# Regrouping the two-half row-maximum pieces of the attention ring: one head and two query tiles per PSUM bank, with matching ACT, DVE and PE code

A Trainium2 kernel in raw Bass, reviewed for correctness before it was run.

## The reference

~~~python
import numpy as np
import jax
import jax.numpy as jnp
def _softmax(x, axis=-1):
    return jax.nn.softmax(x, axis=axis)
def _gelu(x):
    return jax.nn.gelu(x, approximate=True)
def _silu(x):
    return jax.nn.silu(x)
def _sigmoid(x):
    return jax.nn.sigmoid(x)
def _layernorm(x, axis=-1, eps=1e-05):
    m = jnp.mean(x, axis=axis, keepdims=True)
    v = jnp.var(x, axis=axis, keepdims=True)
    return (x - m) / jnp.sqrt(v + eps)
def _scatter_add(tgt, idx, src, axis=0):
    return tgt.at[idx].add(src)
def _segment_sum(src, seg, n):
    return jax.ops.segment_sum(src, seg, n)
kernel_name = 'mk_adaln_d1_jaxref_r8_5e3a0b'
def setup_inputs(seed: int=0):
    np.random.seed(seed)
    _w = jnp.asarray
    def _L0_attn_setup():
        import jax, jax.numpy as jnp
        import numpy as np
        D_MODEL = 128
        N_HEADS = 16
        D_K = D_MODEL // N_HEADS
        THETA = 10000.0
        MAX_SEQ = 256
        def _trunc_normal(key, shape, std):
            return jnp.clip(jax.random.normal(key, shape) * std, -3 * std, 3 * std).astype(jnp.float32)
        def _rope(x, positions):
            d = x.shape[-1]
            inv_freq = THETA ** (-2.0 * jnp.arange(0, d // 2, dtype=jnp.float32) / d)
            angles = positions.astype(jnp.float32)[:, None] * inv_freq[None, :]
            cos, sin = (jnp.cos(angles), jnp.sin(angles))
            xp = x.reshape(x.shape[:-1] + (d // 2, 2))
            x_even, x_odd = (xp[..., 0], xp[..., 1])
            out_even = x_even * cos - x_odd * sin
            out_odd = x_even * sin + x_odd * cos
            return jnp.stack((out_even, out_odd), axis=-1).reshape(x.shape)
        key = jax.random.key(seed)
        kx, kq, kk, kv, ko = jax.random.split(key, 5)
        std = np.sqrt(2.0 / (D_MODEL + D_MODEL))
        x = jax.random.normal(kx, (2, 256, D_MODEL), dtype=jnp.float32)
        W_q = _trunc_normal(kq, (D_MODEL, D_MODEL), std)
        W_k = _trunc_normal(kk, (D_MODEL, D_MODEL), std)
        W_v = _trunc_normal(kv, (D_MODEL, D_MODEL), std)
        W_o = _trunc_normal(ko, (D_MODEL, D_MODEL), std)
        return {'x': x, 'W_q': W_q, 'W_k': W_k, 'W_v': W_v, 'W_o': W_o}
    _L0_attn_in = _L0_attn_setup()
    def _L0_ffn_setup():
        import jax, jax.numpy as jnp
        import numpy as np
        H, I, E_ROUTED, TOP_K = (128, 352, 7, 2)
        B, S = (4, 256)
        def _expert(h, g, u, d):
            return jnp.einsum('...i,hi->...h', jax.nn.silu(h @ g.T) * (h @ u.T), d)
        key = jax.random.key(seed)
        ks = jax.random.split(key, 10)
        sc = 0.02
        return {'x': jax.random.normal(ks[0], (B, S, H), dtype=jnp.float32), 'sg': jax.random.normal(ks[1], (I, H), dtype=jnp.float32) * sc, 'su': jax.random.normal(ks[2], (I, H), dtype=jnp.float32) * sc, 'sd': jax.random.normal(ks[3], (H, I), dtype=jnp.float32) * sc, 'rg': jax.random.normal(ks[4], (E_ROUTED, I, H), dtype=jnp.float32) * sc, 'ru': jax.random.normal(ks[5], (E_ROUTED, I, H), dtype=jnp.float32) * sc, 'rd': jax.random.normal(ks[6], (E_ROUTED, H, I), dtype=jnp.float32) * sc, 'wr': jax.random.normal(ks[7], (E_ROUTED, H), dtype=jnp.float32) * sc, 'rb': jnp.zeros((E_ROUTED,), dtype=jnp.float32)}
    _L0_ffn_in = _L0_ffn_setup()
    _L0_c = _w((lambda *s: np.random.randn(*s).astype(np.float32) * 0.05)(4, 128))
    _L0_wmod = _w((lambda *s: np.random.randn(*s).astype(np.float32) * 0.05)(128, 6 * 128) * 128 ** (-0.5))
    _d = {'L0_attn_x': _L0_attn_in['x'], 'L0_attn_W_q': _L0_attn_in['W_q'], 'L0_attn_W_k': _L0_attn_in['W_k'], 'L0_attn_W_v': _L0_attn_in['W_v'], 'L0_attn_W_o': _L0_attn_in['W_o'], 'L0_ffn_sg': _L0_ffn_in['sg'], 'L0_ffn_su': _L0_ffn_in['su'], 'L0_ffn_sd': _L0_ffn_in['sd'], 'L0_ffn_rg': _L0_ffn_in['rg'], 'L0_ffn_ru': _L0_ffn_in['ru'], 'L0_ffn_rd': _L0_ffn_in['rd'], 'L0_ffn_wr': _L0_ffn_in['wr'], 'L0_ffn_rb': _L0_ffn_in['rb'], 'L0_c': _L0_c, 'L0_wmod': _L0_wmod}
    _x0 = _d['L0_attn_x']
    _d['L0_attn_x'] = jax.random.normal(jax.random.fold_in(jax.random.key(seed), 1), (4, 1024, 128), dtype=_x0.dtype)
    del _x0
    return _d
def reference(L0_attn_x, L0_attn_W_q, L0_attn_W_k, L0_attn_W_v, L0_attn_W_o, L0_ffn_sg, L0_ffn_su, L0_ffn_sd, L0_ffn_rg, L0_ffn_ru, L0_ffn_rd, L0_ffn_wr, L0_ffn_rb, L0_c, L0_wmod):
    def _L0_attn_ref(x, W_q, W_k, W_v, W_o):
        import jax, jax.numpy as jnp
        import numpy as np
        D_MODEL = 128
        N_HEADS = 16
        D_K = D_MODEL // N_HEADS
        THETA = 10000.0
        MAX_SEQ = 256
        def _trunc_normal(key, shape, std):
            return jnp.clip(jax.random.normal(key, shape) * std, -3 * std, 3 * std).astype(jnp.float32)
        def _rope(x, positions):
            d = x.shape[-1]
            inv_freq = THETA ** (-2.0 * jnp.arange(0, d // 2, dtype=jnp.float32) / d)
            angles = positions.astype(jnp.float32)[:, None] * inv_freq[None, :]
            cos, sin = (jnp.cos(angles), jnp.sin(angles))
            xp = x.reshape(x.shape[:-1] + (d // 2, 2))
            x_even, x_odd = (xp[..., 0], xp[..., 1])
            out_even = x_even * cos - x_odd * sin
            out_odd = x_even * sin + x_odd * cos
            return jnp.stack((out_even, out_odd), axis=-1).reshape(x.shape)
        b, s, _ = x.shape
        def split_heads(t):
            return t.reshape(b, s, N_HEADS, D_K).transpose(0, 2, 1, 3)
        Q = split_heads(x @ W_q.T)
        K = split_heads(x @ W_k.T)
        V = split_heads(x @ W_v.T)
        pos = jnp.arange(s)
        Q = _rope(Q, pos)
        K = _rope(K, pos)
        score = jnp.einsum('bnqd,bnkd->bnqk', Q, K) / jnp.sqrt(jnp.float32(D_K))
        causal = jnp.triu(jnp.ones((s, s), dtype=bool), k=1)
        score = jnp.where(causal[None, None], -jnp.inf, score)
        attn = jax.nn.softmax(score, axis=-1)
        out = jnp.einsum('bnqk,bnkd->bnqd', attn, V)
        out = out.transpose(0, 2, 1, 3).reshape(b, s, D_MODEL)
        return out @ W_o.T
    def _L0_ffn_ref(x, sg, su, sd, rg, ru, rd, wr, rb):
        import jax, jax.numpy as jnp
        import numpy as np
        H, I, E_ROUTED, TOP_K = (128, 352, 7, 2)
        B, S = (4, 256)
        def _expert(h, g, u, d):
            return jnp.einsum('...i,hi->...h', jax.nn.silu(h @ g.T) * (h @ u.T), d)
        shared_out = _expert(x, sg, su, sd)
        logits = x @ wr.T + rb
        probs = jax.nn.softmax(logits, axis=-1)
        scores, idx = jax.lax.top_k(probs, TOP_K)
        scores = scores / scores.sum(axis=-1, keepdims=True)
        w = jnp.sum(scores[..., None] * jax.nn.one_hot(idx, E_ROUTED, dtype=x.dtype), axis=-2)
        out = shared_out
        for e in range(E_ROUTED):
            out = out + w[..., e:e + 1] * _expert(x, rg[e], ru[e], rd[e])
        return out
    x = L0_attn_x
    mod = (_silu(L0_c) @ L0_wmod).reshape(L0_c.shape[0], 6, 1, -1)
    sa, ca, ga, sb, cb, gb = (mod[:, 0], mod[:, 1], mod[:, 2], mod[:, 3], mod[:, 4], mod[:, 5])
    ga = (2 * (ga >= 0) - 1) * jnp.maximum(jnp.abs(ga), 0.25)
    gb = (2 * (gb >= 0) - 1) * jnp.maximum(jnp.abs(gb), 0.25)
    h = _layernorm(x, axis=-1) * (1 + ca) + sa
    x = x + ga * _L0_attn_ref(h, L0_attn_W_q, L0_attn_W_k, L0_attn_W_v, L0_attn_W_o)
    h = _layernorm(x, axis=-1) * (1 + cb) + sb
    x = x + gb * _L0_ffn_ref(h, L0_ffn_sg, L0_ffn_su, L0_ffn_sd, L0_ffn_rg, L0_ffn_ru, L0_ffn_rd, L0_ffn_wr, L0_ffn_rb)
    return x
_drawn_inputs = setup_inputs
def setup_inputs(seed=0):
    import zlib
    import numpy as np
    out = dict(_drawn_inputs(seed))
    spreads = {'L0_ffn_rb': (0.0, 0.8)}
    factors = {'L0_ffn_sg': 8.0,
     'L0_ffn_su': 8.0,
     'L0_ffn_sd': 8.0,
     'L0_ffn_rg': 8.0,
     'L0_ffn_ru': 8.0,
     'L0_ffn_rd': 8.0,
     'L0_ffn_wr': 8.0}
    for name, (base, spread) in spreads.items():
        noise = np.random.default_rng([zlib.crc32(name.encode()), seed]).standard_normal(out[name].shape)
        drawn = base * np.exp(spread * noise) if base else spread * noise
        out[name] = jnp.asarray(drawn.astype(out[name].dtype))
    for name, factor in factors.items():
        out[name] = (out[name] * factor).astype(out[name].dtype)
    return out
~~~

## The kernel before

This version failed with a data race:

~~~text
PsumBankConflict: PSUM bank conflict (core 0): PE WRITE(ps) and the earlier PE WRITE(ps) both use PSUM bank 5, partitions 0-31, and nothing orders them: the earlier instruction is PE instruction #117 and engine PE is only synchronized with PE instructions through #100. PSUM collision: two Tensor Engine matmuls from different row tiles (stationary operands at SBUF partitions 0 and 64, tiling mode 64x128) write the same PSUM bank quadrant (partitions 0-127 and 0-127) without ordering. The PE array runs different row tiles of one tiling mode concurrently; on trn2 this is NRT error 1004 (PSUM_COLLISION) at 4 or more fp32 columns per matmul and silently wrong sums at 1-2 columns. Order the two with a semaphore wait, or put them on different banks. (neuron-cc's scheduler fences such pairs, in a pass concourse does not run; Tile serializes the accesses to each PSUM bank.)
Prior Instruction I-10715 :  PE Matmult wait:S[s_qk_in0]>=192 out=[dt.float32@ps_set+2560:[[4096, 128], [1, 256]]] in=[dt.bfloat16@ka0_set+1024:[[2560, 61], [1, 256]], dt.bfloat16@qa0_set+896:[[2048, 61], [1, 128]]] start_tensor_calc=True stop_tensor_calc=True tile_size=(64, 128) tile_position=(0, 0) 
Current Instruction I-10717 :  PE Matmult out=[dt.float32@ps_set+2816:[[4096, 128], [1, 256]]] in=[dt.bfloat16@ka0_set+164864:[[2560, 61], [1, 256]], dt.bfloat16@qa0_set+131968:[[2048, 61], [1, 128]]] start_tensor_calc=True stop_tensor_calc=True tile_size=(64, 128) tile_position=(64, 0)  update:S[s_ring]++1
~~~

Parts that the change does not touch are left out, as marked.

~~~python
from contextlib import ExitStack
import numpy as np
import concourse.bass as bass
from concourse import mybir
F32 = mybir.dt.float32
BF16 = mybir.dt.bfloat16
I32 = mybir.dt.int32
F32R = mybir.dt.float32r
ALU = mybir.AluOpType
ACT = mybir.ActivationFunctionType
AX = mybir.AxisListType
B, S, D = 4, 1024, 128
NH, DK = 16, 8
HQ = 4
NG = NH // HQ
NQ = B * NG
T = 128
TB = S // T
NT = B * TB
CH = 512
NP = 3
RUNS = ((0, NP), (0, 2), (0, 1))
KR = sum(b - a for a, b in RUNS) * DK
HG = 64
KS = HG - NP
HC = HQ // 2
VW = 32
NE, NI = 7, 352
EX = NE + 1
IC = [(0, 128), (128, 128), (256, 96)]
EPS = 1e-5
SCALE = float(DK) ** -0.5
LOW = -3.0e38
CG = CH // T
DW = CH // 2
KW = S + DW
TOP = 2
GRP = 2
GB = B // GRP
GT = NT // GRP
GC = GB * S // CH
NC = GRP * GC
STG = (TOP * GB * S + NE * (T - 1)) // T
ST = GRP * STG
RW = D + 2 * NE
SB = 4
SU = 3 * SB
CST, _at = {}, 0
for _name, _w in (("before", T), ("ones", T), ("steps", GT), ("tiles", STG), ("token", NT), ("pad", RW), ("spare", ST)):
    CST[_name] = (_at, _w)
    _at += _w
CSTW = _at
STEPS = [(c, k, max(0, k - CG * c) * T) for c in range(S // CH) for k in range(CG * (c + 1))]
NS = len(STEPS)
HEAD_BANKS = [
    [(0, 0, T, True), (2, 0, 3 * T, True)],
    [(1, 0, 2 * T, True), (5, CH, 2 * T, True)],
    [(3, 0, CH, True)],
    [(4, CH, T, True), (6, CH, 3 * T, True)],
    [(7, CH, CH, True)],
] + [[(q, 0, CH, False)] for q in range(CG, TB)]
assert TB == 2 * CG == 8 and sum(w for bank in HEAD_BANKS for _, _, w, _ in bank) == T * TB * (TB + 1) // 2
SLOTS = 3
STEP_COST = 60
RING = 3
PAIRED = (7, 6, 5)
ALL_PAIRED = (7, 6, 5, 4)
def head_pieces(j, paired):
    masked = [("masked", 2 * j + g, tuple((q, k0, w) for q, k0, w, _ in bank))
              for bank in HEAD_BANKS if bank[0][3] for g in range(2)]
    plain = [("plain", 2 * j + g, ((q, 0, CH),)) for q in range(CG, TB) if q not in paired for g in range(2)]
    out = []
    for t, q in enumerate(paired):
        out += [("diff", 2 * j, q), ("left", 2 * j, q)] + masked[len(masked) * t // len(paired):len(masked) * (t + 1) // len(paired)]
    return out + plain
def piece_cost(kind, what):
    if kind == "diff":
        return 0
    return 2 * (DW + 70) if kind == "left" else sum(w + 70 for _, _, w in what)
def quad_pieces(n):
    near = [("max", n + 1) + x for x in head_pieces(1, PAIRED)] if n + 1 < NQ else []
    far = [("max", n + 2) + x for x in head_pieces(0, PAIRED)] if n + 2 < NQ else []
    whole = sum(piece_cost(k, w) for j in range(HC) for k, _, w in head_pieces(j, PAIRED))
    slots, total = [], 0
    for s, (_, _, q0) in enumerate(STEPS):
        for j in range(SLOTS):
            total += STEP_COST + CH - q0
            slots.append((total, s * SLOTS + j))
    plan, at = [], 0
    for k, (_, group, kind, h, what) in enumerate(near + far):
        slot = next((x for end, x in slots if at < end * whole / total), NS * SLOTS - 1)
        if near and k == len(near) + min(3, len(far)):
            plan.append((slot, "shift", n + 1, None, None))
        plan.append((slot, kind, group, h, what))
        at += piece_cost(kind, what)
    if near and not far:
        plan.append((8 * SLOTS, "shift", n + 1, None, None))
    units = {NQ - 2: range(4), NQ - 1: range(4, 2 * (B - 1))}.get(n, ())
    if units:
        order = [("turn", units[0])]
        for u in units[1:]:
            order += [("turn", u), ("project", u - 1)]
        order.append(("project", units[-1]))
        first = 3 * SLOTS if n == NQ - 2 else 2
        plan += [(first + k * (NS * SLOTS - first - 2) // len(order), kind, n, None, u)
                 for k, (kind, u) in enumerate(order)]
    out = []
    for x in range(NS * SLOTS):
        if x == 3 * SLOTS and n:
            out.append((x, "norm", n - 1, None, 1))
        if x == 7 * SLOTS:
            out.append((x, "norm", n, None, 0))
        out += [e for e in plan if e[0] == x]
    return out
def first_pieces():
    out = [(None, kind, 0, h, what) for j in range(HC) for kind, h, what in head_pieces(j, ALL_PAIRED)]
    out.append((None, "shift", 0, None, None))
    return out + [(None, kind, 1, h, what) for kind, h, what in head_pieces(0, ALL_PAIRED)]
RING_PIECES, RING_AT = [], {}
for _n, _pieces in [("first", first_pieces())] + [(n, quad_pieces(n)) for n in range(NQ)] + [("last", [(None, "norm", NQ - 1, None, 1)])]:
    RING_AT[_n] = range(len(RING_PIECES), len(RING_PIECES) + len(_pieces))
    RING_PIECES += _pieces
RING_INDEX = {e[1:]: x for x, e in enumerate(RING_PIECES)}
BY_ACT = {kind: [x for x, e in enumerate(RING_PIECES) if e[1] == kind] for kind in ("shift", "diff")}
BY_DVE = [x for x, e in enumerate(RING_PIECES) if e[1] not in BY_ACT]
TAKEN = {x: t for which in (BY_DVE, *BY_ACT.values()) for t, x in enumerate(which)}
SHIFT_STEP = {RING_PIECES[x][2]: RING_PIECES[x][0] // SLOTS for x in BY_ACT["shift"] if RING_PIECES[x][0] is not None}
LAST_MAX = {n: max(x for x, e in enumerate(RING_PIECES) if e[2] == n and e[3] is not None) for n in range(NQ)}
FIRST_MAX = {n: min(x for x, e in enumerate(RING_PIECES) if e[2] == n and e[3] is not None) for n in range(NQ)}
def adaln_block(nc, x_d, wq_d, wk_d, wv_d, wo_d, sw_g_d, sw_u_d, sw_d_d, wr_d, rb_d, c_d, wmod_d,
                cos_d, sin_d, eye_d, tri_d, cst_d, ones_d, out_d):
    qs_d = nc.dram_tensor("q_parts_scratch", [NQ, NP, DK * HQ, S], BF16, kind="Internal").ap()
    ks_d = nc.dram_tensor("k_parts_scratch", [NQ, NP, DK * HQ, KW], BF16, kind="Internal").ap()
    slot_d = nc.dram_tensor("slot_rows_scratch", [ST * T, RW], F32, kind="Internal").ap()
    y_d = nc.dram_tensor("routed_results_scratch", [TOP * B * S + ST * T, D], F32, kind="Internal").ap()
    ctx = ExitStack()
    with ctx:
        def sb(name, shape, dt=F32, at=None):
            return (at or ctx).enter_context(nc.sbuf_tensor(name, shape, dt))
        def sem(name):
            return ctx.enter_context(nc.semaphore(name))
        xs = sb("xs", [T, NT, D])
# ... lines 143 to 251 left out
        ps = ctx.enter_context(nc.psum_tensor("ps", [128, 8, CH], F32))
# ... lines 253 to 374 left out
        def third(i, r):
            return i + r // 3
        def ring_bank(x):
            return 5 + x % RING
        def ring_written(eng, x):
            eng.wait_ge(s_ring, x + 1)
        def ring_taken(eng, x):
            if x >= 0:
                eng.wait_ge({"shift": s_shift_free, "diff": s_above}.get(RING_PIECES[x][1], s_ring_free), TAKEN[x] + 1)
        def quads(eng, body):
            body(0, 0)
# ... lines 386 to 395 left out
        FIRST_PART = (slice(0, TB), slice(TB, NT))
        TURN = (5, 6)
        GROUPED = 7
        PART = (slice(0, (B - 1) * TB), slice((B - 1) * TB, NT))
        GTILES = [slice(g * GT, (g + 1) * GT) for g in range(GRP)]
# ... lines 401 to 406 left out
        def _(sp):
            sp.dma_start(c_t[:], c_d).then_inc(s_c, 16)
            xv = x_d.rearrange("(t p) d -> p t d", p=T)
            for b in range(B):
                sp.dma_start(xs[:, b * TB:(b + 1) * TB, :], xv[:, b * TB:(b + 1) * TB, :]).then_inc(s_x[b], 16)
            for dst, src in ((wo[:], wo_d), (tri[:], tri_d), (wr[:], wr_d),
                             (rb[:], rb_d[0:1, :].to_broadcast((128, NE))), (cst[:], cst_d)):
                sp.dma_start(dst, src).then_inc(s_in, 16)
            for m in range(3):
                for g in range(2):
                    sp.dma_start(ka[m][g * HG + KR:(g + 1) * HG, :], ones_d.bitcast(BF16)).then_inc(s_ones, 16)
                    sp.dma_start(qa[m][g * HG + KR:g * HG + KS, :], ones_d[0:KS - KR, 0:HC * S // 2].bitcast(BF16)).then_inc(s_ones, 16)
            def spill(b):
                for p, cut in enumerate((s_hi, s_mid, s_parts)):
                    for w, scr in enumerate((qs_d, ks_d)):
# ... lines 422 to 425 left out
                        dst = scr[b * NG:(b + 1) * NG, at, :, :].rearrange("g r s -> r g s")
                        sp.dma_start(dst, qk_parts[:, b % 2, w, p, 0:KW if w else S]).then_inc(s_spill[b % 2], 16)
            def load_quad(i, r):
                n, m = quad(i, r), r % 3
                q = qs_d[n].rearrange("p (d j g) s -> g (p d) j s", j=HC, g=2)
                k = ks_d[n].rearrange("p (d j g) s -> g (p d) j s", j=HC, g=2)
                for g in range(2):
                    at = g * HG
                    for first, stop in RUNS:
# ... lines 435 to 437 left out
                        dst_k = ka[m][at:at + rows_in, :].rearrange("r (j s) -> r j s", s=KW)
                        sp.dma_start(dst_q, q[g, q0:q0 + rows_in, :, :]).then_inc(s_qk_in[m], 16)
                        sp.dma_start(dst_k, k[g, k0:k0 + rows_in, :, :]).then_inc(s_qk_in[m], 16)
                        at += rows_in
            def load_shift(i, r):
                m = r % 3
                sp.wait_ge(s_mparts, quad(i, r) + 1)
                for g in range(2):
                    for p in range(NP):
                        row = g * HG + KS + p
                        sp.dma_start(qa[m][row:row + 1, :].rearrange("o (a t) -> o a t", t=T),
                                     mparts[m][g * HC * TB:(g + 1) * HC * TB, p, :]).then_inc(s_m_in[m], 16)
            UNIT = 16 * 2 * NP
            for b in range(B):
# ... lines 452 to 484 left out
            load_expert(1)
            sp.wait_ge(s_ring_free, len(BY_DVE))
            for c, (i0, w) in enumerate(IC):
                sp.dma_start(wd[0:w, :, c, :], sw_d_d[1:EX, i0:i0 + w, :].rearrange("e p h -> p e h")).then_inc(s_wd, 16)
# ... lines 489 to 529 left out
        def _(pool):
# ... lines 531 to 554 left out
            def gates():
                pool.wait_ge(s_raw, 4)
                pool.wait_ge(s_in, 16 * 5)
                for k, g in enumerate((gate_a, gate_b)):
                    row = g[:].rearrange("p b d -> p (b d)")
                    sign, mag = gtmp[:, 0, :], gtmp[:, 1, :]
                    nc.gpsimd.tensor_scalar(sign, row, 0.0, 2.0, ALU.is_ge, ALU.mult).then_inc(s_gsign, 1)
                    pool.wait_ge(s_gsign, 2 * k + 1)
                    nc.gpsimd.tensor_scalar(sign, sign, -1.0, None, ALU.add).then_inc(s_gsign, 1)
                    pool.wait_ge(s_gsign, 2 * k + 2)
                    nc.gpsimd.tensor_tensor(mag, row, sign, ALU.mult).then_inc(s_gmag, 1)
                    pool.wait_ge(s_gmag, 2 * k + 1)
                    nc.gpsimd.tensor_scalar(mag, mag, 0.25, None, ALU.max).then_inc(s_gmag, 1)
                    pool.wait_ge(s_gmag, 2 * k + 2)
                    nc.gpsimd.tensor_tensor(row, sign, mag, ALU.mult).then_inc(s_gates, 1)
                    pool.wait_ge(s_gates, k + 1)
                nc.gpsimd.tensor_scalar(mod2_rows[:, 1, :, :], mod2_rows[:, 1, :, :], 1.0, None, ALU.add).then_inc(s_gates, 1)
                nc.gpsimd.tensor_tensor(wo_gated[:], wo[:].unsqueeze(1).to_broadcast((D, B, D)), gate_a[:], ALU.mult).then_inc(s_wo, 1)
                pool.wait_ge(s_gates, 3)
            def shared_weights(n):
# ... lines 575 to 577 left out
                else:
                    c, (i0, w) = n - 1, IC[n - 1]
                    pool.wait_ge(s_wds, 16 * len(IC))
                    nc.gpsimd.tensor_tensor(wds_gated[0:w, :, c, :], wds[0:w, c:c + 1, :].to_broadcast((w, B, D)),
                                            gate_b[0:w, :, :], ALU.mult).then_inc(s_wds_gated, 1)
# ... lines 583 to 612 left out
            def scatter(k, t):
                nc.gpsimd.indirect_dma_start(slot_d, bass.IndirectOffsetOnAxis(ap=slot[:, k, t:t + 1], axis=0),
                                             rows[:, t, :], None).then_inc(s_scatter[t // GT], 16)
            def modulate_rows(n):
                b, ts = n * CG // TB, slice(n * CG, (n + 1) * CG)
# ... lines 618 to 623 left out
                nc.gpsimd.tensor_tensor(rows[:, ts, 0:D], rows[:, ts, 0:D],
                                        mod2_rows[:, 0, b:b + 1, :].to_broadcast((T, CG, D)), ALU.add).then_inc(s_rows, 1)
            for n in range(GC):
                modulate_rows(n)
# ... lines 628 to 643 left out
            def slot_step(i, r):
                at = tile(i, r, -2)
                if at:
# ... lines 647 to 652 left out
                    nc.gpsimd.tensor_tensor(s_dest[:, d:d + 1], srow[:, j, bass.ds(D + NE + e, 1)].bitcast(I32),
                                            cst[:, bass.ds(CST["spare"][0] + t, 1)].bitcast(I32), ALU.add).then_inc(s_meta, 1)
                at = tile(i, r, 3)
                if at:
# ... lines 657 to 673 left out
            for n in range(GC, NC):
                ts = slice(n * CG, (n + 1) * CG)
                pool.wait_ge(s_y_in[n], 16 * TOP)
                nc.gpsimd.tensor_tensor(y_in[0][:, ts, :], y_in[0][:, ts, :], y_in[1][:, ts, :], ALU.add).then_inc(s_y_sum, 1)
        @block.scalar
        def _(act):
# ... lines 680 to 704 left out
            def project(n):
                b, u, cols = n // 2, n % 2, slice(n % 2 * CH, (n % 2 + 1) * CH)
                for w in range(2):
                    act.wait_ge(s_sum, n * 2 + w + 1)
                    nc.scalar.activation(qk_parts[:, b % 2, w, 0, cols], rot[:, u, w, 0, :], ACT.Copy).then_inc(s_hi, 1)
                if u == 0:
                    act.wait_ge(s_kd, b + 1)
                    nc.scalar.activation(qk_parts[:, b % 2, 1, 0, S:KW], kd[:, b % 2, 0, :], ACT.Copy).then_inc(s_kd_hi, 1)
                for w in range(2):
                    act.wait_ge(s_rest, n * 2 + w + 1)
                    nc.scalar.activation(qk_parts[:, b % 2, w, 1, cols], rot[:, u, w, 1, :], ACT.Copy).then_inc(s_mid, 1)
                if u == 0:
                    act.wait_ge(s_kd_rest, b + 1)
                    nc.scalar.activation(qk_parts[:, b % 2, 1, 1, S:KW], kd[:, b % 2, 1, :], ACT.Copy).then_inc(s_kd_mid, 1)
                act.wait_ge(s_v, n + 1)
                act.sem_inc(s_seen_act, 1)
                nc.scalar.activation(
                    v_all[:, b * NG:(b + 1) * NG, u * CG:(u + 1) * CG, :].rearrange("p g j e -> p j g e"),
                    ps[:, 6 + u, :].rearrange("p (j g e) -> p j g e", j=CG, g=NG), ACT.Copy).then_inc(s_v_free, 1)
            modulate(0)
            modulate(1)
            normalise1(2)
            for n in range(2 * B):
                if n + 3 < 2 * B:
                    normalise1(n + 3)
                project(n)
                if n + 2 < 2 * B:
                    modulate(n + 2)
            act.wait_ge(s_modps, 1)
            for bank, dst in enumerate((gate_a[:], gate_b[:], mod2_rows[:, 0, :, :], mod2_rows[:, 1, :, :])):
                nc.scalar.activation(dst, ps[:, bank, :].rearrange("p (b d) -> p b d", b=B), ACT.Copy).then_inc(s_raw, 1)
            def shift_out(n):
                x = RING_INDEX["shift", n, None, None]
                neg = ps[0:HQ * TB, ring_bank(x), 0:T]
                ring_written(act, x)
                if n:
                    act.wait_ge(s_mparts, n)
                nc.scalar.activation(mneg[:], neg, ACT.Copy, scale=-1.0)
                nc.scalar.activation(mparts[n % 3][:, 0, :], neg, ACT.Copy, scale=-1.0).then_inc(s_shift_free, 1)
            def keep_above(x):
                t = TAKEN[x]
                if t >= 2:
                    ring_taken(act, BY_ACT["diff"][t - 2] + 1)
                ring_written(act, x)
                nc.scalar.activation(above[:, t % 2, :], ps[:, ring_bank(x), :], ACT.Relu).then_inc(s_above, 1)
            def copy_out(i, r, c):
                n = quad(i, r)
                act.wait_ge(s_pv, n * NS + CG + c * 2 * CG)
                if n:
                    ring_written(act, RING_INDEX["norm", n - 1, None, c])
                nc.scalar.activation(outT[:, c, :], ps[:, 4, :], ACT.Copy).then_inc(s_outT, 1)
            def body(i, r):
                n = quad(i, r)
                first = isinstance(i, int) and n == 0
                for s, (c, k, q0) in enumerate(STEPS):
                    if not (first and s < 4):
                        act.wait_ge(s_pv, n * NS + s - 3)
                    for h in range(2):
                        act.wait_ge(s_scores, n * (2 * NS) + 2 * s + h + 1)
                        nc.scalar.activation(probs[s % 4][:, 2 * h:2 * h + 2, 0:CH - q0], ps[:, 2 * h:2 * h + 2, q0:CH],
                                             ACT.Exp, scale=SCALE).then_inc(s_exp, 1)
                        for x in RING_AT[n]:
                            if x in BY_ACT["diff"] and s * SLOTS + h == min(RING_PIECES[x][0], s * SLOTS + 1):
                                keep_above(x)
                    if n + 1 < NQ and s == SHIFT_STEP[n + 1]:
                        shift_out(n + 1)
                    if s == 1 and not first:
                        copy_out(i, r - 1, 1)
                    if s == 5:
# ... lines 774 to 787 left out
            def normalise(n):
                act.wait_ge(s_rstd2, 1 if n * CG < PART[0].stop else 2)
                for t in range(n * CG, (n + 1) * CG):
                    last = nc.scalar.activation(rows[:, t, 0:D], xs[:, t, :], ACT.Identity, scale=rstd[:, t:t + 1],
                                                bias=nbias[:, t:t + 1])
                last.then_inc(s_xn2, 1)
            def modulate2(n):
# ... lines 795 to 801 left out
                nc.scalar.activation(h2_hi[:, n * CH:(n + 1) * CH], ps[:, TURN[u], :], ACT.Identity,
                                     scale=mod2[:, 0, b:b + 1], bias=mod2[:, 1, b:b + 1]).then_inc(s_h2_hi, 1)
            def first_part(e):
                act.wait_ge(s_wraw[e % 2], 32 * (e // 2 + 1))
# ... lines 806 to 854 left out
            def slot_step(i, r):
# ... lines 856 to 870 left out
                if at:
# ... lines 872 to 876 left out
                    act.sem_inc(s_seen_act, 1)
                    nc.scalar.activation(y_s[:, j, :], ps[:, 6, 0:D], ACT.Copy, scale=s_weight[:, bass.ds(t, 1)]).then_inc(s_y, 1)
                at = tile(i, r, 1)
                if at:
# ... lines 881 to 889 left out
        def _(dve):
# ... lines 891 to 895 left out
            V = nc.vector
# ... lines 897 to 902 left out
            def variance(ts, done):
# ... lines 904 to 910 left out
                link(V.tensor_scalar(mean[:, ts], mean[:, ts], 0.5, None, ALU.mult))
                V.scalar_tensor_tensor(rstd[:, ts], part_a[:, ts], 0.25, part_b[:, ts], ALU.mult, ALU.add).then_inc(done, 1)
            def scale1(g):
                ts = FIRST_PART[g]
# ... lines 915 to 941 left out
            scale1(1)
            V.scalar_tensor_tensor(nbias[:, TB:NT], mean[:, TB:NT], -1.0, rstd[:, TB:NT], ALU.mult, ALU.mult).then_inc(s_rstd, 1)
            dve.wait_ge(s_rope, 32)
            for n in range(2 * B):
# ... lines 946 to 950 left out
                def products(w):
# ... lines 952 to 954 left out
                    V.tensor_tensor(ra[w], ps[:, 2 + 2 * w, :], cos[:, cols], ALU.mult)
                    V.tensor_tensor(rb_[w], ps[:, 3 + 2 * w, :], sin[:, cols], ALU.mult).then_inc(s_prod, 1)
                def rotated(w):
                    dve.wait_ge(s_prod, n * 2 + w + 3)
                    V.tensor_tensor(ra[w], ra[w], rb_[w], ALU.add).then_inc(s_sum, 1)
                def rest(w):
                    dve.wait_ge(s_hi, n * 2 + w + 1)
                    V.tensor_tensor(rb_[w], ra[w], qk_parts[:, b % 2, w, 0, cols], ALU.subtract).then_inc(s_rest, 1)
                products(0)
                products(1)
                rotated(0)
                rotated(1)
                if u == 0:
                    if b >= 2:
                        dve.wait_ge(s_kd_low, b - 1)
                    dve.wait_ge(s_sum, n * 2 + 2)
                    V.tensor_tensor(kd[:, b % 2, 0, :], ra[1][:, 0:DW], ra[1][:, DW:CH], ALU.subtract).then_inc(s_kd, 1)
                rest(0)
                rest(1)
                if u == 0:
                    dve.wait_ge(s_kd_hi, b + 1)
                    V.tensor_tensor(kd[:, b % 2, 1, :], kd[:, b % 2, 0, :], qk_parts[:, b % 2, 1, 0, S:KW], ALU.subtract).then_inc(s_kd_rest, 1)
            def masked_maxima(m, bank, h, parts):
                at = 0
                for q, k0, w in parts:
                    last = V.tensor_tensor_reduce(out=junk[:, bank - 5, at:at + w], in0=ps[:, bank, at:at + w],
                                                  in1=tri[:, CH - w:CH], scale=1.0, scalar=LOW, op0=ALU.add, op1=ALU.max,
                                                  accum_out=rowmax[m][:, h, q:q + 1])
                    at += w
                return last
            def full_max(m):
                V.tensor_tensor(rowmax[m][:, :, CG:TB], rowmax[m][:, :, CG:TB], leftmax[m][:], ALU.max).then_inc(s_rowmax, 1)
            dve.wait_ge(s_in, 16 * 5)
            def ring_item(x):
                _, kind, n, h, what = RING_PIECES[x]
                m, bank = n % 3, ring_bank(x)
                if kind in BY_ACT:
                    return
                ring_written(dve, x)
                if h is not None:
                    row = h % 2 * HC + h // 2
                    dve.sem_inc(s_seen_dve, 1)
                    if kind == "masked":
                        last = masked_maxima(m, bank, row, what)
                    elif kind == "left":
                        dve.wait_ge(s_above, TAKEN[x - 1] + 1)
                        for g in range(2):
                            cols = slice(g * DW, (g + 1) * DW)
                            last = V.tensor_tensor_reduce(out=junk[:, bank - 5, cols], in0=ps[:, bank, cols],
                                                          in1=above[:, TAKEN[x - 1] % 2, cols], scale=1.0, scalar=LOW, op0=ALU.add,
                                                          op1=ALU.max, accum_out=leftmax[m][:, g * HC + h // 2, what - CG:what - CG + 1])
                    else:
                        q = what[0][0]
                        last = V.reduce_max(leftmax[m][:, row, q - CG:q - CG + 1], ps[:, bank, :], AX.X)
                    last.then_inc(s_ring_free, 1)
                    if x == LAST_MAX[n]:
                        ring_taken(dve, x)
                        full_max(m)
                elif kind == "turn":
                    V.tensor_copy(oT[:, what % 2, :], ps[:, bank, :]).then_inc(s_ring_free, 1)
                elif kind == "project":
                    xt = xs[:, what * CG:(what + 1) * CG, :]
                    V.tensor_tensor(xt, xt, ps[:, bank, :].rearrange("p (j d) -> p j d", j=CG), ALU.add).then_inc(s_ring_free, 1)
                    ring_taken(dve, x)
                    tile_stats(what * CG, CG)
                elif kind == "norm":
                    if RING_PIECES[x - 1][1] == "norm":
                        ring_taken(dve, x - 1)
                    c = what
                    src = ps[:, bank, :].rearrange("p (j h w) -> p j h w", j=CG, h=HQ)
                    V.reciprocal(recip[:], src[:, :, :, DK]).then_inc(s_link, 1)
                    dve.wait_ge(s_link, chain[0] + 1)
                    dst = o_quads[:, c * CG:(c + 1) * CG, n:n + 1, :]
                    V.tensor_tensor(dst.rearrange("p j n (h d) -> p (j n) h d", h=HQ), src[:, :, :, 0:DK],
                                    recip[:].unsqueeze(3).to_broadcast((T, CG, HQ, DK)), ALU.mult).then_inc(s_ring_free, 1)
                    dve.sem_inc(s_link, 1)
                    chain[0] += 2
            for x in range(len(RING_PIECES) - 1):
                ring_item(x)
            variance(PART[0], s_var2)
# ... lines 1035 to 1040 left out
            for u in range(2):
                n = 2 * b + u
                dve.wait_ge(s_proj, u + 1)
                V.tensor_tensor(xs[:, chunk(n), :], xs[:, chunk(n), :], ps[:, 2 + u, :].rearrange("p (j d) -> p j d", j=CG),
                                ALU.add).then_inc(s_x2, 1)
                dve.wait_ge(s_x2, u + 1)
                tile_stats(n * CG, CG)
            variance(PART[1], s_var2)
            def second2(n):
                cols = slice(n * CH, (n + 1) * CH)
                dve.wait_ge(s_h2_hi, n + 1)
                dve.sem_inc(s_seen_dve, 1)
                V.tensor_tensor(h2_lo[:, cols], turned(n), h2_hi[:, cols].bitcast(F32), ALU.subtract).then_inc(s_split2, 1)
            def logits(n):
                dve.wait_ge(s_lg, n + 1)
                V.tensor_tensor(logit[:, chunk(n), :], ps[:, TURN[n % 2], 0:CG * NE].rearrange("p (j e) -> p j e", j=CG),
                                rb[:].unsqueeze(1).to_broadcast((T, CG, NE)), ALU.add).then_inc(s_lg_free, 1)
            def table(name, p=128):
                at, w = CST[name]
# ... lines 1060 to 1140 left out
            def modulate_rows(n):
# ... lines 1142 to 1146 left out
                V.tensor_tensor(rows[:, ts, 0:D], rows[:, ts, 0:D],
                                mod2_rows[:, 0, b:b + 1, :].to_broadcast((T, CG, D)), ALU.add).then_inc(s_rows_second, 1)
            def hidden(n, c):
                g, (i0, w) = n * len(IC) + c, IC[c]
# ... lines 1151 to 1154 left out
            def shared_sum(n):
                dve.wait_ge(s_dn, n + 1)
                V.tensor_tensor(xs[:, chunk(n), :], xs[:, chunk(n), :], ps[:, 4, :].rearrange("p (j d) -> p j d", j=CG),
                                ALU.add).then_inc(s_shared, 1)
            def second_part(e):
                dve.wait_ge(s_whi, e + 1)
# ... lines 1161 to 1238 left out
            def combine(n, part):
# ... lines 1240 to 1246 left out
                else:
                    V.tensor_tensor(xs[:, ts, :], xs[:, ts, :], acc[:, n % 2, :, :], ALU.add).then_inc(s_res, 1)
            first_combine = ST - 3 * GC + 1
            def slot_step(i, r):
# ... lines 1251 to 1266 left out
            for n in range(GC, NC):
                b, ts = n // 2, chunk(n)
                dve.wait_ge(s_y_sum, n - GC + 1)
                link(V.tensor_tensor(acc[:, n % 2, :, :], y_in[0][:, ts, :], gate_b[:, b:b + 1, :].to_broadcast((T, CG, D)),
                                     ALU.mult))
                V.tensor_tensor(xs[:, ts, :], xs[:, ts, :], acc[:, n % 2, :, :], ALU.add).then_inc(s_res, 1)
        @block.tensor
        def _(pe):
            MM = nc.tensor.matmul
# ... lines 1276 to 1291 left out
            for n in range(2 * B):
                u = n % 2
                pe.wait_ge(s_hT, n + 3)
                for w, mat in enumerate((wq, wk)):
                    pe.wait_ge(s_prod, n * 2 + w + 1)
                    for j in range(2):
                        last = MM(ps[:, 2 + 2 * w + j, :], mat[:, j, :], hT[:, u, :], start=True, stop=True)
                    last.then_inc(s_qk, 1)
                if n == 0:
                    pe.wait_ge(s_mod, 1)
                elif n >= 2:
                    pe.wait_ge(s_v_free, n - 1)
                for j in range(CG):
                    last = MM(ps[:, 6 + u, j * D:(j + 1) * D], hT[:, u, j * T:(j + 1) * T], wv[:], start=True, stop=True)
                last.then_inc(s_v, 1)
                if n + 2 < 2 * B:
                    turn(n + 2)
            pe.wait_ge(s_prod, 2 * 2 * B + 2)
            pe.wait_ge(s_cb, 1)
            for bank, j in enumerate((2, 5, 3, 4)):
                for b in range(B):
                    last = MM(ps[:, bank, b * D:(b + 1) * D], c_b[:, b, :], wmod[:, j, :], start=True, stop=True)
            last.then_inc(s_modps, 1)
            def row_scores(m, bank, h, parts):
                g0, c0, d0 = h % 2 * HG, h // 2 * S, h // 2 * KW
                at = 0
                for q, k0, w in parts:
                    last = MM(ps[:, bank, at:at + w], qa[m][g0:g0 + KS, c0 + q * T:c0 + (q + 1) * T],
                              ka[m][g0:g0 + KS, d0 + k0:d0 + k0 + w], start=True, stop=True)
                    at += w
                return last
            def paired_scores(x, m, j, q):
                for g, second in ((0, 0), (1, 1), (1, 0), (0, 1)):
                    k0 = j * KW + (DW if second else S)
                    last = MM(ps[:, ring_bank(x + second), g * DW:(g + 1) * DW], qa[m][g * HG:g * HG + KS, j * S + q * T:j * S + (q + 1) * T],
                              ka[m][g * HG:g * HG + KS, k0:k0 + DW], start=True, stop=True)
                    if g != second:
                        last.then_inc(s_ring, 1)
            def ring_write(x):
                _, kind, n, h, what = RING_PIECES[x]
                m, bank = n % 3, ring_bank(x)
                if kind == "left":
                    return
                ring_taken(pe, x - RING)
                if kind == "diff":
                    if x == FIRST_MAX[n]:
                        pe.wait_ge(s_qk_in[m], (n // 3 + 1) * (2 * 2 * len(RUNS) * 16))
                    ring_taken(pe, x + 1 - RING)
                    paired_scores(x, m, h // 2, what)
                    return
                if h is not None:
                    if x == FIRST_MAX[n]:
                        pe.wait_ge(s_qk_in[m], (n // 3 + 1) * (2 * 2 * len(RUNS) * 16))
                    last = row_scores(m, bank, h, what)
                elif kind == "turn":
                    b, u = what // 2, what % 2
                    for j in range(CG):
                        last = nc.tensor.transpose(ps[:, bank, j * T:(j + 1) * T], o_rows[:, u * CG + j, b, :], eye[:])
                elif kind == "project":
                    b, u = what // 2, what % 2
                    pe.wait_ge(s_wo, 1)
                    ring_taken(pe, RING_INDEX["turn", n, None, what])
                    for j in range(CG):
                        last = MM(ps[:, bank, j * D:(j + 1) * D], oT[:, u, j * T:(j + 1) * T], wo_gated[:, b, :],
                                  start=True, stop=True)
                elif kind == "shift":
                    pe.wait_ge(s_rowmax, n + 1)
                    last = nc.tensor.transpose(ps[0:HQ * TB, bank, 0:T],
                                               rowmax[m][:].rearrange("p h q -> p (h q)"), eye[:])
                else:
                    pe.wait_ge(s_outT, 2 * n + what + 1)
                    for j in range(CG):
                        last = nc.tensor.transpose(ps[:, bank, j * T:(j + 1) * T], outT[:, what, j * T:(j + 1) * T], eye[:])
                last.then_inc(s_ring, 1)
            pe.wait_ge(s_v_free, 2 * B)
            pe.wait_ge(s_ones, 16 * 3 * 2 * 2)
            for x in RING_AT["first"]:
                ring_write(x)
# ... lines 1370 to 1415 left out
            ring_write(RING_AT["last"][0])
            pe.wait_ge(s_ring_free, len(BY_DVE))
            b = B - 1
            for u in range(2):
# ... lines 1420 to 1423 left out
            def turn_normalised(n):
                u = n % 2
                pe.wait_ge(s_xn2, n + 1)
                if n < 2:
                    pe.wait_ge(s_ring_free, len(BY_DVE))
                else:
                    pe.wait_ge(s_h2_hi, n - 1)
# ... lines 1431 to 1439 left out
            def counts(g):
# ... lines 1441 to 1446 left out
                last.then_inc(s_prefix, 1)
            def gate_up(n, pieces=range(len(IC))):
                cols = slice(n * CH, (n + 1) * CH)
                for c in pieces:
# ... lines 1451 to 1459 left out
            def down(n):
                pe.wait_ge(s_hid, (n + 1) * len(IC))
                needs(pe, s_shared, n)
                for j in range(CG):
# ... lines 1464 to 1480 left out
            pe.wait_ge(s_ws_lo, 1)
            pe.wait_ge(s_wds_gated, len(IC))
            gate_up(0, (0, 1))
            router(3)
# ... lines 1485 to 1510 left out
            pe.wait_ge(s_expert, GRP)
            pe.wait_ge(s_wd, 16 * len(IC))
            pe.wait_ge(s_wlo, NE)
            pe.wait_ge(s_shared, NC)
# ... lines 1515 to 1562 left out
_INS = ["x", "wq", "wk", "wv", "wo", "gate", "up", "down", "wr", "rb", "c", "wmod", "cos", "sin", "eye", "tri", "cst", "ones"]
def kernel(L0_attn_x, L0_attn_W_q, L0_attn_W_k, L0_attn_W_v, L0_attn_W_o, L0_ffn_sg, L0_ffn_su, L0_ffn_sd,
           L0_ffn_rg, L0_ffn_ru, L0_ffn_rd, L0_ffn_wr, L0_ffn_rb, L0_c, L0_wmod):
    import concourse.bacc as bacc
    from concourse.bass_utils import run_bass_kernel_spmd
    def rows(w, swap):
        w = np.asarray(w).reshape(NG, HQ, DK, D)
        if swap:
# ... lines 1571 to 1581 left out
    cst = {"before": np.arange(T)[:, None] < np.arange(T)[None, :], "ones": np.ones((T, T)),
           "steps": np.tile(T * np.arange(GT), (T, 1)), "tiles": np.tile(np.arange(STG), (T, 1)),
# ... lines 1584 to 1600 left out
    for name, a in zip(_INS, vals):
        a = np.ascontiguousarray(a)
        arrays[f"in_{name}"] = a
        args.append(nc.dram_tensor(f"in_{name}", a.shape, mybir.dt.from_np(a.dtype), kind="ExternalInput").ap())
    out = nc.dram_tensor("out", (B * S, D), F32, kind="ExternalOutput").ap()
# ... lines 1606 to 1609 left out
~~~

## The change

For query tiles 4 to 7 (only 7 and 6 where `PAIRED[1]` is used) the row maximum over the first 512 keys is taken from two 256-key halves: ScalarE keeps relu(left − right), and VectorE adds the right half and reduces. The earlier grouping put both row groups of the PE array into one PSUM bank. This version gives each row-maximum piece a single head and packs two query tiles side by side, so each of these pieces writes its bank from one row tile and all of them share `row_scores`. Two independent pieces are placed between the "diff" and "left" pieces so that ScalarE has time to produce `above`.

~~~diff
--- before.py
+++ after.py
@@ -62,26 +62,28 @@
 assert TB == 2 * CG == 8 and sum(w for bank in HEAD_BANKS for _, _, w, _ in bank) == T * TB * (TB + 1) // 2
 SLOTS = 3
 STEP_COST = 60
 RING = 3
-PAIRED = (7, 6, 5)
-ALL_PAIRED = (7, 6, 5, 4)
+PAIRED = (((7, 6), (5, 4)), ((7, 6),))
 def head_pieces(j, paired):
     masked = [("masked", 2 * j + g, tuple((q, k0, w) for q, k0, w, _ in bank))
               for bank in HEAD_BANKS if bank[0][3] for g in range(2)]
-    plain = [("plain", 2 * j + g, ((q, 0, CH),)) for q in range(CG, TB) if q not in paired for g in range(2)]
+    alone = [q for q in range(CG, TB) if q not in sum(paired, ())]
+    others = masked + [("plain", 2 * j + g, ((q, 0, CH),)) for q in alone for g in range(2)]
     out = []
-    for t, q in enumerate(paired):
-        out += [("diff", 2 * j, q), ("left", 2 * j, q)] + masked[len(masked) * t // len(paired):len(masked) * (t + 1) // len(paired)]
-    return out + plain
+    for t, rows in enumerate(paired):
+        inner = others[len(others) * t // len(paired):len(others) * (t + 1) // len(paired)]
+        out += [("diff", 2 * j + g, rows) for g in range(2)] + inner[:2]
+        out += [("left", 2 * j + g, rows) for g in range(2)] + inner[2:]
+    return out
 def piece_cost(kind, what):
     if kind == "diff":
         return 0
     return 2 * (DW + 70) if kind == "left" else sum(w + 70 for _, _, w in what)
 def quad_pieces(n):
-    near = [("max", n + 1) + x for x in head_pieces(1, PAIRED)] if n + 1 < NQ else []
-    far = [("max", n + 2) + x for x in head_pieces(0, PAIRED)] if n + 2 < NQ else []
-    whole = sum(piece_cost(k, w) for j in range(HC) for k, _, w in head_pieces(j, PAIRED))
+    near = [("max", n + 1) + x for x in head_pieces(1, PAIRED[1])] if n + 1 < NQ else []
+    far = [("max", n + 2) + x for x in head_pieces(0, PAIRED[0])] if n + 2 < NQ else []
+    whole = sum(piece_cost(k, w) for j in range(HC) for k, _, w in head_pieces(j, PAIRED[j]))
     slots, total = [], 0
     for s, (_, _, q0) in enumerate(STEPS):
         for j in range(SLOTS):
             total += STEP_COST + CH - q0
@@ -112,11 +114,11 @@
             out.append((x, "norm", n, None, 0))
         out += [e for e in plan if e[0] == x]
     return out
 def first_pieces():
-    out = [(None, kind, 0, h, what) for j in range(HC) for kind, h, what in head_pieces(j, ALL_PAIRED)]
+    out = [(None, kind, 0, h, what) for j in range(HC) for kind, h, what in head_pieces(j, PAIRED[0])]
     out.append((None, "shift", 0, None, None))
-    return out + [(None, kind, 1, h, what) for kind, h, what in head_pieces(0, ALL_PAIRED)]
+    return out + [(None, kind, 1, h, what) for kind, h, what in head_pieces(0, PAIRED[0])]
 RING_PIECES, RING_AT = [], {}
 for _n, _pieces in [("first", first_pieces())] + [(n, quad_pieces(n)) for n in range(NQ)] + [("last", [(None, "norm", NQ - 1, None, 1)])]:
     RING_AT[_n] = range(len(RING_PIECES), len(RING_PIECES) + len(_pieces))
     RING_PIECES += _pieces
@@ -740,12 +742,14 @@
                 if n:
                     act.wait_ge(s_mparts, n)
                 nc.scalar.activation(mneg[:], neg, ACT.Copy, scale=-1.0)
                 nc.scalar.activation(mparts[n % 3][:, 0, :], neg, ACT.Copy, scale=-1.0).then_inc(s_shift_free, 1)
+            def left_of(x):
+                return RING_INDEX[("left",) + RING_PIECES[x][2:]]
             def keep_above(x):
                 t = TAKEN[x]
                 if t >= 2:
-                    ring_taken(act, BY_ACT["diff"][t - 2] + 1)
+                    ring_taken(act, left_of(BY_ACT["diff"][t - 2]))
                 ring_written(act, x)
                 nc.scalar.activation(above[:, t % 2, :], ps[:, ring_bank(x), :], ACT.Relu).then_inc(s_above, 1)
             def copy_out(i, r, c):
                 n = quad(i, r)
@@ -996,14 +1000,15 @@
                     dve.sem_inc(s_seen_dve, 1)
                     if kind == "masked":
                         last = masked_maxima(m, bank, row, what)
                     elif kind == "left":
-                        dve.wait_ge(s_above, TAKEN[x - 1] + 1)
-                        for g in range(2):
-                            cols = slice(g * DW, (g + 1) * DW)
+                        t = TAKEN[RING_INDEX["diff", n, h, what]]
+                        dve.wait_ge(s_above, t + 1)
+                        for k, q in enumerate(what):
+                            cols = slice(k * DW, (k + 1) * DW)
                             last = V.tensor_tensor_reduce(out=junk[:, bank - 5, cols], in0=ps[:, bank, cols],
-                                                          in1=above[:, TAKEN[x - 1] % 2, cols], scale=1.0, scalar=LOW, op0=ALU.add,
-                                                          op1=ALU.max, accum_out=leftmax[m][:, g * HC + h // 2, what - CG:what - CG + 1])
+                                                          in1=above[:, t % 2, cols], scale=1.0, scalar=LOW, op0=ALU.add,
+                                                          op1=ALU.max, accum_out=leftmax[m][:, row, q - CG:q - CG + 1])
                     else:
                         q = what[0][0]
                         last = V.reduce_max(leftmax[m][:, row, q - CG:q - CG + 1], ps[:, bank, :], AX.X)
                     last.then_inc(s_ring_free, 1)
@@ -1319,31 +1324,19 @@
                     last = MM(ps[:, bank, at:at + w], qa[m][g0:g0 + KS, c0 + q * T:c0 + (q + 1) * T],
                               ka[m][g0:g0 + KS, d0 + k0:d0 + k0 + w], start=True, stop=True)
                     at += w
                 return last
-            def paired_scores(x, m, j, q):
-                for g, second in ((0, 0), (1, 1), (1, 0), (0, 1)):
-                    k0 = j * KW + (DW if second else S)
-                    last = MM(ps[:, ring_bank(x + second), g * DW:(g + 1) * DW], qa[m][g * HG:g * HG + KS, j * S + q * T:j * S + (q + 1) * T],
-                              ka[m][g * HG:g * HG + KS, k0:k0 + DW], start=True, stop=True)
-                    if g != second:
-                        last.then_inc(s_ring, 1)
             def ring_write(x):
                 _, kind, n, h, what = RING_PIECES[x]
                 m, bank = n % 3, ring_bank(x)
-                if kind == "left":
-                    return
                 ring_taken(pe, x - RING)
-                if kind == "diff":
-                    if x == FIRST_MAX[n]:
-                        pe.wait_ge(s_qk_in[m], (n // 3 + 1) * (2 * 2 * len(RUNS) * 16))
-                    ring_taken(pe, x + 1 - RING)
-                    paired_scores(x, m, h // 2, what)
-                    return
                 if h is not None:
                     if x == FIRST_MAX[n]:
                         pe.wait_ge(s_qk_in[m], (n // 3 + 1) * (2 * 2 * len(RUNS) * 16))
-                    last = row_scores(m, bank, h, what)
+                    parts = what
+                    if kind in ("diff", "left"):
+                        parts = tuple((q, S if kind == "diff" else DW, DW) for q in what)
+                    last = row_scores(m, bank, h, parts)
                 elif kind == "turn":
                     b, u = what // 2, what % 2
                     for j in range(CG):
                         last = nc.tensor.transpose(ps[:, bank, j * T:(j + 1) * T], o_rows[:, u * CG + j, b, :], eye[:])
~~~

## The check

The check is the build for the chip, then a run in the instruction-level simulator with its race detector on. The run must end, and the outputs must be finite and agree with the reference within bounds. The ways it can end:

A. it passes
B. a data race: two accesses to the same memory (SBUF, PSUM or DRAM) that nothing orders, a PSUM bank conflict among them
C. a semaphore race: a wait that different increments can meet, or an increment or clear that is not ordered with a wait and can change what the wait sees
D. deadlock or hang: instructions wait on each other for ever, whether the build finds the cycle, the simulator stops, or the run times out
E. NaN or inf turns up in an output or on the way
F. wrong values: finite, but they differ from the reference by more than the check allows
G. a read of memory that was never written or still holds another tile's data, or an access out of bounds
H. the build refuses the kernel: no space, an operand or instruction that the hardware rules do not allow, or a check of the builder such as low-precision accumulation
I. the chip stops the program with an error

## The review, before the run

**PSUM banks 5–7, PE against PE.** Every row-maximum piece now goes through `row_scores(m, bank, h, parts)` with one `g0 = h % 2 * HG`, so one bank never receives two row tiles inside such a piece. Across pieces, `ring_taken(pe, x - RING)` orders reuse:
- x=3 (row tile 64, bank 5) waits `s_above >= 1`, which ACT raises after waiting for x=0.
- x=4 in bank 6 waits `s_above >= 2`.
- x=5 in bank 7 waits for DVE's release of x=2.

The earlier collision, which the Trainium skill's PSUM page describes for two row tiles writing one bank and quadrant, is closed.

**`s_ring`.** There is one increment per piece, in order, on PE. `ring_written` waits for x+1. Safe.

**`above`, two slots.** Diffs come in pairs, and their lefts precede the next pair. ACT waits for `left_of(BY_ACT["diff"][t - 2])`, and DVE waits `s_above >= t + 1`. The key `("left",) + RING_PIECES[x][2:]` exists and is unique. Safe if each diff is kept exactly once, at its place.

**Indices and numerics.** "diff" reads key columns S..S+256, which hold K_left − K_right; "left" reads 256..512. R + relu(L − R) is max(L, R). Tile k of `what` occupies columns k·DW on PE and DVE alike. `row = h % 2 * HC + h // 2` equals the old index. With `PAIRED[1]`, tiles 5 and 4 come as "plain", so all of `leftmax` is written before `full_max`. `LAST_MAX[n]` is always a DVE piece. Safe.

**"First" phase.** It has 18 + 18 pieces, a shift, then 18 more: 55 pieces and 12 diffs. The PE and DVE order is consistent. The ACT loop for it is not shown.

**ACT inside the quad body: least trusted.** The unchanged dispatch is

`if x in BY_ACT["diff"] and s * SLOTS + h == min(RING_PIECES[x][0], s * SLOTS + 1): keep_above(x)`

It is meant to pick the diffs whose slot lies in 3s..3s+2. The `min` folds offset 2 onto h=1, but nothing bounds the slot from above. Any later slot also gives `min(...) = 3s + 1`, which matches at h=1 of every earlier step.

Real slots for quad 0:
- A masked head pair costs 6240 and a left costs 652. Head pair j=1 costs 9872 and j=0 costs 8848, so `whole` is 18720. The slot total is 15984.
- The two near diffs (x=55, 56) get slot 0 and match only at s=0, h=0. That is correct.
- The far part begins at 9872, which scales to about 8429. Step 5 ends at 7992, so the first two far diffs (x=73, 74) get slot 18. The other two, at 14366, get slot 25.

At s=0, h=1 the test for x=73 is `0 + 1 == min(18, 1)`, which is true. ACT therefore runs `keep_above(73)` right after the second exp of step 0. Its `ring_taken` on the near left can be met, because that left has slot 1. Then `ring_written(act, 73)` waits for `s_ring >= 74`.

By the slot plan, PE writes piece 73 in step 6. Before that, PE needs exps of steps 1 and later: the scores reuse banks 0–3, and the PV products need `probs`. Those exps sit behind the blocked wait in ACT's in-order stream. No other engine increments `s_ring`. ACT waits for PE and PE waits for ACT.

The PE body is partly left out, but bank reuse alone prevents it from reaching step 6 without ACT. The previous version collided on its first ring piece, so this dispatch was never reached there. Had it not blocked, the repeated calls would also over-count `s_above`.

**Could something fail sooner?** The first phase has ordered writers and readers for each bank and for `above`. `s_ring`, `s_above` and `s_ring_free` each have one incrementing engine. Operand kinds match the earlier build. The simulator should reach quad 0 and stop there.

Chances: A 4%, B 5%, C 2%, D 84%, E 1%, F 2%, G 1%, H 1%, I 0%.

Forecast: D.

## The result

The version deadlocked.

~~~text
DeadlockException: Deadlock detected!
simulate(): machine quiescent with 16 timeline(s) still parked — deadlock:
  core 0 I-11015: parked on DeviceAcquire { device: Engine { engine: PE, component: WAIT_STAGE }, role: OTHER, parts: DeviceParts { mask: 65535, mode: 0 } }
  core 0 I-11015: parked on SemWait { wait: SyncWait { sync_type: semaphore, id: 164, ant_name: Some("s_exp"), wait_mode: sem_ge_imm, wait_value: Some(3), wait_reg: None }, receive_overhead_ns: 29 }
  core 0 I-11016: parked on DeviceAcquire { device: Engine { engine: PE, component: WAIT_STAGE }, role: OTHER, parts: DeviceParts { mask: 65535, mode: 0 } }
  core 0 I-11018: parked on DeviceAcquire { device: Engine { engine: PE, component: WAIT_STAGE }, role: OTHER, parts: DeviceParts { mask: 65535, mode: 0 } }
  core 0 I-11020: parked on DeviceAcquire { device: Engine { engine: PE, component: WAIT_STAGE }, role: OTHER, parts: DeviceParts { mask: 65535, mode: 0 } }
  core 0 I-11021: parked on DeviceAcquire { device: Engine { engine: PE, component: WAIT_STAGE }, role: OTHER, parts: DeviceParts { mask: 65535, mode: 0 } }
  core 0 I-11024: parked on DeviceAcquire { device: Engine { engine: PE, component: WAIT_STAGE }, role: OTHER, parts: DeviceParts { mask: 65535, mode: 0 } }
  core 0 I-187: parked on SemWait { wait: SyncWait { sync_type: semaphore, id: 159, ant_name: Some("s_mparts"), wait_mode: sem_ge_imm, wait_value: Some(2), wait_reg: None }, receive_overhead_ns: 0 }
  core 0 I-3696: parked on SemWait { wait: SyncWait { sync_type: semaphore, id: 147, ant_name: Some("s_ring"), wait_mode: sem_ge_imm, wait_value: Some(74), wait_reg: None }, receive_overhead_ns: 8 }
  core 0 I-3698: parked on DeviceAcquire { device: Engine { engine: Activation, component: WAIT_STAGE }, role: OTHER, parts: DeviceParts { mask: 65535, mode: 0 } }
  core 0 I-7965: parked on SemWait { wait: SyncWait { sync_type: semaphore, id: 147, ant_name: Some("s_ring"), wait_mode: sem_ge_imm, wait_value: Some(64), wait_reg: None }, receive_overhead_ns: 11 }
  core 0 I-900: parked on SemWait { wait: SyncWait { sync_type: semaphore, id: 164, ant_name: Some("s_exp"), wait_mode: sem_ge_imm, wait_value: Some(4), wait_reg: None }, receive_overhead_ns: 8 }
  Core 0: PE waits for ACT, ACT waits for PE.
  The program has branches, so an instruction said to be still to come may never run.
  Core 0: PE is stuck at I-11015 (Matmult, kernel.py:1394): s_exp (Sem164) is 2 and must be >= 3. ACT I-3707 (Activation, kernel.py:768) would add 1, but comes 7 instructions after I-3696, where ACT is stuck; 381 more instructions would add to it.
[cut]
~~~

## The repair

A later version passed the same check. Against the failing version:

~~~diff
--- before.py
+++ after.py
@@ -762,19 +762,19 @@
                 first = isinstance(i, int) and n == 0
                 for s, (c, k, q0) in enumerate(STEPS):
                     if not (first and s < 4):
                         act.wait_ge(s_pv, n * NS + s - 3)
                     for h in range(2):
                         act.wait_ge(s_scores, n * (2 * NS) + 2 * s + h + 1)
                         nc.scalar.activation(probs[s % 4][:, 2 * h:2 * h + 2, 0:CH - q0], ps[:, 2 * h:2 * h + 2, q0:CH],
                                              ACT.Exp, scale=SCALE).then_inc(s_exp, 1)
                         for x in RING_AT[n]:
-                            if x in BY_ACT["diff"] and s * SLOTS + h == min(RING_PIECES[x][0], s * SLOTS + 1):
+                            if x in BY_ACT["diff"] and (s, h) == (RING_PIECES[x][0] // SLOTS, min(RING_PIECES[x][0] % SLOTS, 1)):
                                 keep_above(x)
                     if n + 1 < NQ and s == SHIFT_STEP[n + 1]:
                         shift_out(n + 1)
                     if s == 1 and not first:
                         copy_out(i, r - 1, 1)
                     if s == 5:
                         copy_out(i, r, 0)
                     if s == 7 and first:
                         act.wait_ge(s_ws_in, 32)
~~~

## Why

The fault is in ScalarE's quad body, in a line the change did not touch:

`if x in BY_ACT["diff"] and s * SLOTS + h == min(RING_PIECES[x][0], s * SLOTS + 1):`

The `min` is meant to fold the third slot of a step onto h=1. It has no bound that keeps a later step's piece out. At h=1 the left side is 3s + 1, and the right side is also 3s + 1 for every slot of 3s + 1 or more. A "diff" planned for a later step therefore matches at h=1 of every earlier step.

The numbers for quad 0:
- The "first" phase has 55 pieces, so quad 0 starts at x=55. Its near part has 18 pieces, x=55 to 72. The first far piece is x=73, a "diff".
- Its cost position is 9872 of 18720, which scales to about 8429 of 15984. Step 5 ends at 7992 and slot 18 ends at 8564, so x=73 has slot 18, in step 6.
- At s=0, h=1 the test is `0 + 1 == min(18, 1)`, which is true.

So ScalarE calls `keep_above(73)` right after the second exp of step 0. Its `ring_taken` wait concerns x=59, the left of x=55, and can be met. Then `ring_written(act, 73)` waits for `s_ring` to reach 74. The tool shows I-3696 parked on exactly that value.

In code order, ScalarE has the two exps of step 0, then this wait, then the first exp of step 1, which would be the third increment of `s_exp`. PE has a wait for `s_exp` of at least 3, and only later the write of piece 73, planned in step 6. The tool reports "s_exp (Sem164) is 2 and must be >= 3" and "PE waits for ACT, ACT waits for PE." The increments also place the stop in quad 0: 2 done, 1 at I-3707 and 381 more make 384, which is 16 quads times 12 steps times 2.

The other parked waits follow from this. I-7965 waits for `s_ring` to reach 64, so PE had not yet completed piece 63, far short of 73. The wait for `s_mparts` of 2 needs a later `shift_out` on ScalarE.

The repair replaces only the test:

`(s, h) == (RING_PIECES[x][0] // SLOTS, min(RING_PIECES[x][0] % SLOTS, 1))`

Slot 18 now matches only s=6, h=0, and slot 25 only s=8, h=1. Under the old test a slot-18 diff would have matched seven times and a slot-25 diff nine times. The repair removes the early wait and the repeated calls together, so it cures the fault. The repaired version passed the check.

The regrouping itself is not the cause: `row_scores` for all maxima, `left_of`, the DVE tile loop and the new `PAIRED` all stand in the passing version. By reading, the version before had the same defect: its second near diff has slot 4 and would also match at s=0, h=1. That was not run, since that version stopped at its first ring piece with the bank conflict.

The left-out lines leave open what PE's instruction at line 1394 computes and which engine holds I-900. Neither affects the cycle.

## On a chip

Yes, by the code the chip would hang too: the waits are ordinary semaphore waits in two in-order streams, and each needs an increment behind the other's wait. The Trainium skill's page "Debugging Trainium Hangs" names an unsatisfiable set of semaphore waits as a cause of a kernel hang and describes the timeout that ends such a run. No chip run is shown.

## The review in hindsight

The review named the fault, the mechanism and the letter. The deciding step was to treat the unchanged ScalarE dispatch as suspect and put real slots into it: "At s=0, h=1 the test for x=73 is `0 + 1 == min(18, 1)`, which is true." From there it derived the wait "for `s_ring >= 74`", the value the tool printed for I-3696, and the stop after the second exp of step 0, which agrees with `s_exp` standing at 2.

Two things made that possible. It computed the costs and the slot table instead of trusting the plan, and it numbered the ring pieces so that x=73 was known to be the first far diff. It also noted that the version before never reached this line, so that version's run says nothing about it.

It closed the first phase as safe, and the stop in quad 0 bears that out. PE's body was left out, and the review rested instead on the reuse of banks 0–3 and on `probs`, which was enough.

## What to carry to other kernels

When a test assigns planned pieces to loop trips, count for each piece how many trips match; it must be exactly one. A `min` that clamps a planned position to the current trip also captures every later position, so put in a piece from a late trip and try trip 0. When a change cures a fault that stopped an earlier run at its first piece, the unchanged code after that point was not tested by that run, and it deserves the same tracing as the new lines.
